# First version of a two-layer ViT tower as one raw five-engine kernel with hand-placed semaphores and hardware loops over two token halves

A Trainium2 kernel in raw Bass, reviewed for correctness before it was run.

## The reference

~~~python
import numpy as np
import jax
import jax.numpy as jnp
def _softmax(x, axis=-1):
    return jax.nn.softmax(x, axis=axis)
def _gelu(x):
    return jax.nn.gelu(x, approximate=True)
def _silu(x):
    return jax.nn.silu(x)
def _sigmoid(x):
    return jax.nn.sigmoid(x)
def _layernorm(x, axis=-1, eps=1e-05):
    m = jnp.mean(x, axis=axis, keepdims=True)
    v = jnp.var(x, axis=axis, keepdims=True)
    return (x - m) / jnp.sqrt(v + eps)
def _scatter_add(tgt, idx, src, axis=0):
    return tgt.at[idx].add(src)
def _segment_sum(src, seg, n):
    return jax.ops.segment_sum(src, seg, n)
kernel_name = 'mk_vit_tower_d2_tok_img1024_r4_13e01c'
def setup_inputs(seed: int=0):
    np.random.seed(seed)
    _w = jnp.asarray
    def _rec_inputs():
        import jax
        import jax.numpy as jnp
        _rk = jax.random.key(seed)
        x = -0.000222058 + 0.999998 * jax.random.normal(jax.random.fold_in(_rk, 1), (64, 3, 64, 64), jnp.float32)
        return x
    x = _rec_inputs()
    def _L0_tok_setup():
        import jax, jax.numpy as jnp
        import numpy as np
        IMG, PS, C, OUT = (64, 16, 3, 256)
        NP = IMG // PS
        IN_FEAT = C * PS * PS
        key = jax.random.key(seed)
        k1, k2, k3, k4 = jax.random.split(key, 4)
        x = jax.random.normal(k1, (128, C, IMG, IMG), dtype=jnp.float32)
        W = jax.random.normal(k2, (OUT, IN_FEAT), dtype=jnp.float32) / np.sqrt(IN_FEAT)
        b = jax.random.normal(k3, (OUT,), dtype=jnp.float32) * 0.01
        pos_emb = jax.random.normal(k4, (NP * NP, OUT), dtype=jnp.float32)
        return {'x': x, 'W': W, 'b': b, 'pos_emb': pos_emb}
    _L0_tok_all = _L0_tok_setup()
    _L0_tok_in = {k: v for k, v in _L0_tok_all.items() if k in ('W', 'b', 'pos_emb')}
    del _L0_tok_all
    def _L0_attn_setup():
        import jax, jax.numpy as jnp
        import numpy as np
        import math
        N_HEADS, D_HEAD, D_MODEL = (16, 64, 256)
        B, S = (4, 512)
        NEG_MASK = -100000.0
        key = jax.random.key(seed)
        ks = jax.random.split(key, 9)
        bound = math.sqrt(6.0 / (D_MODEL + D_HEAD))
        def w(k):
            return jax.random.uniform(k, (N_HEADS, D_MODEL, D_HEAD), jnp.float32, -bound, bound)
        return {'x': jax.random.normal(ks[0], (B, S, D_MODEL), jnp.float32), 'Q_w': w(ks[1]), 'Q_b': jnp.zeros((N_HEADS, D_HEAD), jnp.float32), 'K_w': w(ks[2]), 'K_b': jnp.zeros((N_HEADS, D_HEAD), jnp.float32), 'V_w': w(ks[3]), 'V_b': jnp.zeros((N_HEADS, D_HEAD), jnp.float32), 'O_w': jax.random.uniform(ks[4], (N_HEADS, D_HEAD, D_MODEL), jnp.float32, -bound, bound), 'O_b': jnp.zeros((D_MODEL,), jnp.float32)}
    _L0_attn_all = _L0_attn_setup()
    _L0_attn_in = {k: v for k, v in _L0_attn_all.items() if k in ('Q_w', 'Q_b', 'K_w', 'K_b', 'V_w', 'V_b', 'O_w', 'O_b')}
    del _L0_attn_all
    def _L0_ffn_setup():
        import jax, jax.numpy as jnp
        import numpy as np
        EXP_W, MAN_W = (4, 3)
        EXP_MAC, MAN_MAC = (5, 10)
        B, S, D = (8, 512, 256)
        H = 4 * D
        def float_quantize(x, exp, man):
            bias = 2 ** (exp - 1) - 1
            min_exp = 1 - bias
            max_val = (2.0 - 2.0 ** (-man)) * 2.0 ** bias
            ax = jnp.abs(x)
            e = jnp.floor(jnp.log2(jnp.where(ax > 0, ax, 1.0)))
            e = jnp.maximum(e, float(min_exp))
            scale = jnp.exp2(e - man)
            q = jnp.round(x / scale) * scale
            q = jnp.where(jnp.abs(q) > max_val, jnp.sign(x) * jnp.inf, q)
            return jnp.where(ax == 0, x, q)
        key = jax.random.key(seed)
        k = jax.random.split(key, 5)
        return {'x': jax.random.normal(k[0], (B, S, D), dtype=jnp.float32), 'w1': jax.random.normal(k[1], (H, D), dtype=jnp.float32) * 0.02, 'b1': jax.random.normal(k[2], (H,), dtype=jnp.float32) * 0.02, 'w2': jax.random.normal(k[3], (D, H), dtype=jnp.float32) * 0.02, 'b2': jax.random.normal(k[4], (D,), dtype=jnp.float32) * 0.02}
    _L0_ffn_all = _L0_ffn_setup()
    _L0_ffn_in = {k: v for k, v in _L0_ffn_all.items() if k in ('w1', 'b1', 'w2', 'b2')}
    del _L0_ffn_all
    def _L1_attn_setup():
        import jax, jax.numpy as jnp
        import numpy as np
        B, L, E, H, D = (4, 512, 256, 16, 64)
        def alibi_matrix(n, n_heads, causal=True):
            idx = jnp.arange(n, dtype=jnp.float32)
            dists = -jnp.abs(idx[None, :] - idx[:, None])
            slopes = 2.0 ** (-jnp.linspace(1.0, 8.0, n_heads, dtype=jnp.float32))
            alibi = slopes[:, None, None] * dists[None, :, :]
            if causal:
                causal_ok = idx[:, None] >= idx[None, :]
                alibi = jnp.where(causal_ok[None, :, :], alibi, -jnp.inf)
            return alibi[None]
        key = jax.random.key(seed)
        k1, k2, k3 = jax.random.split(key, 3)
        X = jax.random.normal(k1, (B, L, E), dtype=jnp.float32)
        s_in = 1.0 / np.sqrt(E)
        s_hd = 1.0 / np.sqrt(H * D)
        W_qkv = jax.random.uniform(k2, (E, H * 3 * D), jnp.float32, -s_in, s_in)
        b_qkv = jnp.zeros((H * 3 * D,), jnp.float32)
        W_out = jax.random.uniform(k3, (H * D, E), jnp.float32, -s_hd, s_hd)
        b_out = jnp.zeros((E,), jnp.float32)
        return {'X': X, 'W_qkv': W_qkv, 'b_qkv': b_qkv, 'W_out': W_out, 'b_out': b_out}
    _L1_attn_all = _L1_attn_setup()
    _L1_attn_in = {k: v for k, v in _L1_attn_all.items() if k in ('W_qkv', 'b_qkv', 'W_out', 'b_out')}
    del _L1_attn_all
    def _L1_ffn_setup():
        import jax, jax.numpy as jnp
        import numpy as np
        INT8_MAX = 127.0
        def _absmax_scale(x, axes):
            amax = jnp.max(jnp.abs(x), axis=axes, keepdims=True)
            return jnp.maximum(amax, 1e-12) / INT8_MAX
        key = jax.random.key(seed)
        k1, k2 = jax.random.split(key)
        lhs = jax.random.normal(k1, (4, 2048, 256), dtype=jnp.float32)
        rhs = jax.random.normal(k2, (256, 256), dtype=jnp.float32)
        return {'lhs': lhs, 'rhs': rhs}
    _L1_ffn_all = _L1_ffn_setup()
    _L1_ffn_in = {k: v for k, v in _L1_ffn_all.items() if k in ('rhs',)}
    del _L1_ffn_all
    return {'x': x, 'L0_tok_W': _L0_tok_in['W'], 'L0_tok_b': _L0_tok_in['b'], 'L0_tok_pos_emb': _L0_tok_in['pos_emb'], 'L0_attn_Q_w': _L0_attn_in['Q_w'], 'L0_attn_Q_b': _L0_attn_in['Q_b'], 'L0_attn_K_w': _L0_attn_in['K_w'], 'L0_attn_K_b': _L0_attn_in['K_b'], 'L0_attn_V_w': _L0_attn_in['V_w'], 'L0_attn_V_b': _L0_attn_in['V_b'], 'L0_attn_O_w': _L0_attn_in['O_w'], 'L0_attn_O_b': _L0_attn_in['O_b'], 'L0_ffn_w1': _L0_ffn_in['w1'], 'L0_ffn_b1': _L0_ffn_in['b1'], 'L0_ffn_w2': _L0_ffn_in['w2'], 'L0_ffn_b2': _L0_ffn_in['b2'], 'L1_attn_W_qkv': _L1_attn_in['W_qkv'], 'L1_attn_b_qkv': _L1_attn_in['b_qkv'], 'L1_attn_W_out': _L1_attn_in['W_out'], 'L1_attn_b_out': _L1_attn_in['b_out'], 'L1_ffn_rhs': _L1_ffn_in['rhs']}
def reference(x, L0_tok_W, L0_tok_b, L0_tok_pos_emb, L0_attn_Q_w, L0_attn_Q_b, L0_attn_K_w, L0_attn_K_b, L0_attn_V_w, L0_attn_V_b, L0_attn_O_w, L0_attn_O_b, L0_ffn_w1, L0_ffn_b1, L0_ffn_w2, L0_ffn_b2, L1_attn_W_qkv, L1_attn_b_qkv, L1_attn_W_out, L1_attn_b_out, L1_ffn_rhs):
    import jax
    import jax.numpy as jnp
    def _L0_tok_ref(x, W, b, pos_emb):
        import jax, jax.numpy as jnp
        import numpy as np
        IMG, PS, C, OUT = (64, 16, 3, 256)
        NP = IMG // PS
        IN_FEAT = C * PS * PS
        B = x.shape[0]
        p = x.reshape(B, C, NP, PS, NP, PS).transpose(0, 1, 2, 4, 3, 5)
        p = p.transpose(0, 2, 3, 1, 4, 5)
        p = p.reshape(B, NP * NP, IN_FEAT)
        out = jnp.einsum('bnf,of->bno', p, W) + b + pos_emb
        return out
    def _L0_attn_ref(x, Q_w, Q_b, K_w, K_b, V_w, V_b, O_w, O_b):
        import jax, jax.numpy as jnp
        import numpy as np
        import math
        N_HEADS, D_HEAD, D_MODEL = (16, 64, 256)
        B, S = (4, 512)
        NEG_MASK = -100000.0
        q = jnp.einsum('bpm,hmd->bphd', x, Q_w) + Q_b
        k = jnp.einsum('bpm,hmd->bphd', x, K_w) + K_b
        v = jnp.einsum('bpm,hmd->bphd', x, V_w) + V_b
        logits = jnp.einsum('bqhd,bkhd->bhqk', q, k) / math.sqrt(D_HEAD)
        s = logits.shape[-1]
        causal = jnp.triu(jnp.ones((s, s), dtype=bool), k=1)
        logits = jnp.where(causal, NEG_MASK, logits)
        scores = jax.nn.softmax(logits, axis=-1)
        attn = jnp.einsum('bhqk,bkhd->bqhd', scores, v)
        return jnp.einsum('bqhd,hdm->bqm', attn, O_w) + O_b
    def _L0_ffn_ref(x, w1, b1, w2, b2):
        import jax, jax.numpy as jnp
        import numpy as np
        EXP_W, MAN_W = (4, 3)
        EXP_MAC, MAN_MAC = (5, 10)
        B, S, D = (8, 512, 256)
        H = 4 * D
        def float_quantize(x, exp, man):
            bias = 2 ** (exp - 1) - 1
            min_exp = 1 - bias
            max_val = (2.0 - 2.0 ** (-man)) * 2.0 ** bias
            ax = jnp.abs(x)
            e = jnp.floor(jnp.log2(jnp.where(ax > 0, ax, 1.0)))
            e = jnp.maximum(e, float(min_exp))
            scale = jnp.exp2(e - man)
            q = jnp.round(x / scale) * scale
            q = jnp.where(jnp.abs(q) > max_val, jnp.sign(x) * jnp.inf, q)
            return jnp.where(ax == 0, x, q)
        h = jax.nn.relu(jnp.einsum('bsd,hd->bsh', x, w1) + b1)
        hq = float_quantize(h, EXP_W, MAN_W)
        wq = float_quantize(w2, EXP_W, MAN_W)
        bq = float_quantize(b2, EXP_MAC, MAN_MAC)
        out = jnp.einsum('bsh,dh->bsd', hq, wq) + bq
        out = float_quantize(out, EXP_MAC, MAN_MAC)
        return out
    def _L1_attn_ref(X, W_qkv, b_qkv, W_out, b_out):
        import jax, jax.numpy as jnp
        import numpy as np
        B, L, E, H, D = (4, 512, 256, 16, 64)
        def alibi_matrix(n, n_heads, causal=True):
            idx = jnp.arange(n, dtype=jnp.float32)
            dists = -jnp.abs(idx[None, :] - idx[:, None])
            slopes = 2.0 ** (-jnp.linspace(1.0, 8.0, n_heads, dtype=jnp.float32))
            alibi = slopes[:, None, None] * dists[None, :, :]
            if causal:
                causal_ok = idx[:, None] >= idx[None, :]
                alibi = jnp.where(causal_ok[None, :, :], alibi, -jnp.inf)
            return alibi[None]
        b, l, _ = X.shape
        qkv = X @ W_qkv + b_qkv
        qkv = qkv.reshape(b, l, H, 3, D)
        Q, K, V = (qkv[..., 0, :], qkv[..., 1, :], qkv[..., 2, :])
        scale = D ** 0.5
        alibi = alibi_matrix(l, H, causal=True)
        scores = jnp.einsum('bqhd,bkhd->bhqk', Q, K) / scale + alibi
        weights = jax.nn.softmax(scores, axis=-1)
        attn = jnp.einsum('bhqk,bkhd->bqhd', weights, V)
        attn = attn.reshape(b, l, H * D)
        return attn @ W_out + b_out
    def _L1_ffn_ref(lhs, rhs):
        import jax, jax.numpy as jnp
        import numpy as np
        INT8_MAX = 127.0
        def _absmax_scale(x, axes):
            amax = jnp.max(jnp.abs(x), axis=axes, keepdims=True)
            return jnp.maximum(amax, 1e-12) / INT8_MAX
        lhs_scale = _absmax_scale(lhs, (2,))
        rhs_scale = _absmax_scale(rhs, (0,))
        q_lhs = jnp.clip(jnp.round(lhs / lhs_scale), -INT8_MAX, INT8_MAX).astype(jnp.int8)
        q_rhs = jnp.clip(jnp.round(rhs / rhs_scale), -INT8_MAX, INT8_MAX).astype(jnp.int8)
        acc = jax.lax.dot_general(q_lhs, q_rhs, (((2,), (0,)), ((), ())), preferred_element_type=jnp.int32)
        return acc.astype(jnp.float32) * lhs_scale * rhs_scale
    h = _L0_tok_ref(x, L0_tok_W, L0_tok_b, L0_tok_pos_emb)
    h = h + _L0_attn_ref(_layernorm(h, axis=-1), L0_attn_Q_w, L0_attn_Q_b, L0_attn_K_w, L0_attn_K_b, L0_attn_V_w, L0_attn_V_b, L0_attn_O_w, L0_attn_O_b)
    h = h + _L0_ffn_ref(_layernorm(h, axis=-1), L0_ffn_w1, L0_ffn_b1, L0_ffn_w2, L0_ffn_b2)
    h = h + _L1_attn_ref(_layernorm(h, axis=-1), L1_attn_W_qkv, L1_attn_b_qkv, L1_attn_W_out, L1_attn_b_out)
    h = h + _L1_ffn_ref(_layernorm(h, axis=-1), L1_ffn_rhs)
    return h
_drawn_inputs = setup_inputs
def setup_inputs(seed=0):
    import zlib
    import numpy as np
    out = dict(_drawn_inputs(seed))
    spreads = {'L0_attn_Q_b': (0.0, 0.1),
     'L0_attn_K_b': (0.0, 0.8),
     'L0_attn_V_b': (0.0, 0.1),
     'L0_attn_O_b': (0.0, 0.1),
     'L1_attn_b_qkv': (0.0, 0.317),
     'L1_attn_b_out': (0.0, 0.1)}
    factors = {'L0_tok_b': 4.118, 'L0_ffn_b1': 7.534, 'L0_ffn_b2': 5.248}
    for name, (base, spread) in spreads.items():
        noise = np.random.default_rng([zlib.crc32(name.encode()), seed]).standard_normal(out[name].shape)
        drawn = base * np.exp(spread * noise) if base else spread * noise
        out[name] = jnp.asarray(drawn.astype(out[name].dtype))
    for name, factor in factors.items():
        out[name] = (out[name] * factor).astype(out[name].dtype)
    return out
~~~

## The kernel

A first version; none has passed the check yet.

The kernel keeps all 1024 tokens on chip. It runs patch embedding, causal attention, an fp8 MLP, ALiBi attention and an int8 matmul, with the middle three stages looping over two halves of 512 tokens. PE fills a ring of four PSUM banks emptied by ScalarE and a ring of two double-bank slots emptied by VectorE. GpSimd computes the layernorm power and adds the output biases. Attention scores are cut to 32-wide diagonal windows, and counting semaphores with per-trip offsets order all the work.

~~~python
from contextlib import ExitStack
import numpy as np
import concourse.bass as bass
from concourse import mybir
ALU = mybir.AluOpType
ACT = mybir.ActivationFunctionType
AX = mybir.AxisListType
F32 = mybir.dt.float32
BF16 = mybir.dt.bfloat16
FP16 = mybir.dt.float16
FP8 = mybir.dt.float8e4
P = 128
IMAGES, PATCHES, D, HEADS, DH = 64, 16, 256, 16, 64
TOKENS = IMAGES * PATCHES
TILES = TOKENS // P
HALVES = 2
HT = TILES // HALVES
HALF = HT * P
KD = D // P
FEAT = 3 * 16 * 16
KF = FEAT // P
PAIRS = HEADS // 2
QUADS = HEADS // 4
HDIM = HEADS * DH
FFN = 4 * D
KH = FFN // P
WIN = 32
GROUPS = P // WIN
UNIT = 4 * HT
EPS = 1e-5
NEG_MASK = -100000.0
FAR = -3.0e38
INT8_MAX = 127.0
MAGIC = 1.5 * 2.0 ** 23
A_SETUP = 4
A_FIRST = HT
QK_AT = [0, 8, 14, 20]
V_AT = [4, 24]
T_AT = 28
AV_AT = [12, 18, 32, 34]
A_ATTN = 36
A_FFN = KH + HT
A_BASE = [A_SETUP + A_FIRST]
for uses in (A_ATTN, A_FFN, A_ATTN):
    A_BASE.append(A_BASE[-1] + HALVES * uses)
D_ATTN = PAIRS + HT // 2
D_OUT = HT // 2
D_BASE = [HALVES * D_OUT]
for uses in (D_ATTN, D_OUT, D_ATTN):
    D_BASE.append(D_BASE[-1] + HALVES * uses)
A_RING, D_RING = 4, 2
def build(nc, t):
    with ExitStack() as ctx:
        def sb(name, shape, dt=F32):
            return ctx.enter_context(nc.sbuf_tensor(name, shape, dt))
        def sem(name):
            return ctx.enter_context(nc.semaphore(name))
        patches = sb("patches", [P, KF, TOKENS])
        tok_w = sb("tok_w", [P, KF, D])
        tok_bias = sb("tok_bias", [P, D])
        pos = sb("pos", [P, D])
        wqkv = [sb(f"wqkv{l}", [P, KD, 3 * HDIM]) for l in range(2)]
        wo = [sb(f"wo{l}", [P, PAIRS, D]) for l in range(2)]
        bqkv = [sb(f"bqkv{l}", [P, 3 * PAIRS]) for l in range(2)]
        bq8 = [sb(f"bq8_{l}", [P, PAIRS]) for l in range(2)]
        bo = [sb(f"bo{l}", [P, D]) for l in range(2)]
        w1 = sb("w1", [P, KD, FFN])
        b1 = sb("b1", [P, KH])
        w2 = sb("w2", [P, KH, D])
        w2q = sb("w2q", [P, KH, D], FP8)
        b2 = sb("b2", [P, D])
        b2q = sb("b2q", [P, D], FP16)
        keep = sb("keep", [P, WIN])
        masked = sb("masked", [P, WIN])
        alibi = sb("alibi", [P, HEADS, WIN])
        ident = sb("ident", [P, P])
        identb = sb("identb", [P, P], BF16)
        ones = sb("ones", [P, P])
        h = sb("h", [P, TILES, D])
        xn = sb("xn", [P, HT, D])
        xt = sb("xt", [P, KD, HALF])
        qt = sb("qt", [P, 2, 2, HALF])
        kt = sb("kt", [P, 2, 2, HALF])
        v = sb("v", [P, 2, HT, HDIM // 2])
        ot = patches[:, 0:PAIRS * HALF // TOKENS, :].rearrange("p k (a n) -> p (k a) n", n=HALF)
        S = sb("S", [P, 2, UNIT, WIN])
        pt = sb("pt", [P, 2, UNIT, P])
        rowmax = sb("rowmax", [P, UNIT])
        rowsum = sb("rowsum", [P, UNIT])
        rinv = sb("rinv", [P, UNIT])
        hq = sb("hq", [P, KH, HALF], FP8)
        o16 = sb("o16", [P, 2, D], FP16)
        stats = sb("stats", [P, HT, 6])
        mv = sb("mv", [P, TILES, 2])
        veps = sb("veps", [P, HT])
        mhalf = sb("mhalf", [P, HT])
        rstd = sb("rstd", [P, TILES])
        rT = sb("rT", [P, KD, D])
        rmax = sb("rmax", [P, KD])
        rscale = sb("rscale", [P, KD])
        rrec = sb("rrec", [P, KD])
        rqT = sb("rqT", [P, KD, D], BF16)
        rdiag = sb("rdiag", [P, KD, P])
        rq = sb("rq", [P, KD, D], BF16)
        rsb = sb("rsb", [P, D])
        amax = sb("amax", [P, HT])
        tscale = sb("tscale", [P, HT])
        trec = sb("trec", [P, HT])
        xq = sb("xq", [P, HT, D], BF16)
        xqT = sb("xqT", [P, KD, HALF], BF16)
        scaled = sb("scaled", [P, 2, D])
        y = patches[:, KF - 1, :].rearrange("p (i d) -> p i d", d=D)
        abank = [ctx.enter_context(nc.psum_tensor(f"abank{i}", [P, 512], F32)) for i in range(A_RING)]
        dslot = [ctx.enter_context(nc.psum_tensor(f"dslot{i}", [P, 2, 512], F32)) for i in range(D_RING)]
        act_full = sem("act_full")
        act_emptied = sem("act_emptied")
        dve_full = sem("dve_full")
        dve_emptied = sem("dve_emptied")
        dve_step = sem("dve_step")
        shifted = sem("shifted")
        exped = sem("exped")
        pt_ready = sem("pt_ready")
        xn_ready = sem("xn_ready")
        xq_ready = sem("xq_ready")
        var_ready = sem("var_ready")
        rstd_ready = sem("rstd_ready")
        h_biased = sem("h_biased")
        y_ready = sem("y_ready")
        y_out = sem("y_out")
        pool_step = sem("pool_step")
        consts = sem("consts")
        setup = sem("setup")
        rq_ready = sem("rq_ready")
        tokb_ready = sem("tokb_ready")
        loaded = {}
        loads = [
            ("rT", rT[:, :, :], t["rT"]), ("tok_w", tok_w[:, :, :], t["tok_w"]),
            ("patches0", patches[:, :, 0:HALF], t["patches"][:, :, 0:HALF]),
            ("tok_bias", tok_bias[:, :], t["tok_bias"]), ("pos", pos[:, :], t["pos"]),
            ("patches1", patches[:, :, HALF:TOKENS], t["patches"][:, :, HALF:TOKENS]),
            ("bqkv0", bqkv[0][:, :], t["bqkv0"]), ("wqkv0", wqkv[0][:, :, :], t["wqkv0"]),
            ("keep", keep[:, :], t["keep"]), ("masked", masked[:, :], t["masked"]),
            ("bo0", bo[0][:, :], t["bo0"]), ("wo0", wo[0][:, :, :], t["wo0"]),
            ("w2", w2[:, :, :], t["w2"]), ("b2", b2[:, :], t["b2"]),
            ("w1", w1[:, :, :], t["w1"]), ("b1", b1[:, :], t["b1"]),
            ("bqkv1", bqkv[1][:, :], t["bqkv1"]), ("wqkv1", wqkv[1][:, :, :], t["wqkv1"]),
            ("alibi", alibi[:, :, :], t["alibi"]),
            ("bo1", bo[1][:, :], t["bo1"]), ("wo1", wo[1][:, :, :], t["wo1"]),
        ]
        for name, _, _ in loads:
            loaded[name] = sem("ld_" + name)
        block = ctx.enter_context(nc.Block())
        @block.sync
        def _(sp):
            for name, dst, src in loads:
                sp.dma_start(dst, src).then_inc(loaded[name], 16)
            out = t["out"].rearrange("(t p) d -> p t d", p=P)
            for i in range(TILES // 2):
                sp.wait_ge(y_ready, 2 * i + 2)
                at = (2 * i) % HT
                sp.dma_start(out[:, 2 * i:2 * i + 2, :], y[:, at:at + 2, :]).then_inc(y_out, 16)
            sp.wait_ge(y_out, 16 * (TILES // 2))
        @block.gpsimd
        def _(pool):
            pool.memset(ident[:, :], 0.0).then_inc(pool_step, 1)
            pool.wait_ge(pool_step, 1)
            pool.affine_select(out=ident[:, :], in_=ident[:, :], compare_op=ALU.not_equal, fill=1.0, base=0,
                               pattern=[[-1, P]], channel_multiplier=1).then_inc(pool_step, 1)
            pool.wait_ge(pool_step, 2)
            pool.tensor_copy(identb[:, :], ident[:, :]).then_inc(consts, 1)
            pool.memset(ones[:, :], 1.0).then_inc(consts, 1)
            pool.memset(mhalf[:, :], -0.5).then_inc(consts, 1)
            pool.memset(pt[:, 0, :, :], 0.0).then_inc(consts, 1)
            pool.memset(pt[:, 1, :, :], 0.0).then_inc(consts, 1)
            pool.wait_ge(loaded["tok_bias"], 16)
            pool.wait_ge(loaded["pos"], 16)
            pool.tensor_tensor(tok_bias[:, :], tok_bias[:, :], pos[:, :], ALU.add).then_inc(tokb_ready, 1)
            pool.wait_ge(consts, 3)
            def power(k, half):
                pool.wait_ge(var_ready, k + 1)
                pool.tensor_tensor(rstd[:, bass.ds(half * HT, HT)], veps[:, :], mhalf[:, :], ALU.pow)\
                    .then_inc(rstd_ready, 1)
            def attention(layer, stage):
                pool.wait_ge(loaded[f"bo{layer}"], 16)
                with pool.Fori(0, HALVES) as half:
                    pool.wait_ge(xn_ready, half + (2 * stage + 1))
                    for i in range(HT):
                        at = h[:, bass.ds(half * HT + i, 1), :]
                        last = pool.tensor_tensor(at, at, bo[layer][:, :].rearrange("p (a d) -> p a d", a=1),
                                                  ALU.add)
                    last.then_inc(h_biased, 1)
                    power(half + (2 * stage + 2), half)
            for half in range(HALVES):
                power(half, half)
            attention(0, 0)
            with pool.Fori(0, HALVES) as half:
                power(half + 4, half)
            attention(1, 2)
        @block.tensor
        def _(pe):
            def a_use(n, at):
                if not (isinstance(n, int) and n < A_RING):
                    pe.wait_ge(act_emptied, n + (1 - A_RING))
                return abank[at % A_RING]
            def d_use(n, at):
                if not (isinstance(n, int) and n < D_RING):
                    pe.wait_ge(dve_emptied, n + (1 - D_RING))
                return dslot[at % D_RING]
            def transposes(n, at):
                for i in range(HT):
                    bank = a_use(n + i, at + i)
                    for k in range(KD):
                        mm = pe.transpose(bank[:, k * P:(k + 1) * P], xn[:, i, k * P:(k + 1) * P], ident[:, :])
                    mm.then_inc(act_full, 1)
            pe.wait_ge(consts, 2)
            pe.wait_ge(rq_ready, 2)
            for k in range(KD):
                bank = a_use(k, k)[:, 0:D // 2].bitcast(BF16)
                for c in range(KD):
                    mm = pe.transpose(bank[:, c * P:(c + 1) * P], rqT[:, c, k * P:(k + 1) * P], identb[:, :])
                mm.then_inc(act_full, 1)
            for c in range(KD):
                pe.matmul(a_use(KD + c, KD + c)[:, 0:P], ones[:, :], rdiag[:, c, :], start=True, stop=True)\
                    .then_inc(act_full, 1)
            pe.wait_ge(loaded["tok_w"], 16)
            for half in range(HALVES):
                pe.wait_ge(loaded[f"patches{half}"], 16)
                for s in range(D_OUT):
                    slot = d_use(half * D_OUT + s, s)
                    for e in range(2):
                        i = half * HT + 2 * s + e
                        for k in range(KF):
                            mm = pe.matmul(slot[:, e, 0:D], patches[:, k, i * P:(i + 1) * P], tok_w[:, k, :],
                                           start=(k == 0), stop=(k == KF - 1))
                    mm.then_inc(dve_full, 1)
            pe.wait_ge(xn_ready, 1)
            transposes(A_SETUP, A_SETUP)
            def attention(layer, stage):
                pe.wait_ge(loaded[f"wqkv{layer}"], 16)
                pe.wait_ge(loaded[f"wo{layer}"], 16)
                w, wout = wqkv[layer], wo[layer]
                with pe.Fori(0, HALVES) as half:
                    a0 = half * A_ATTN + A_BASE[stage]
                    d0 = half * D_ATTN + D_BASE[stage]
                    def project_qk(q):
                        at = QK_AT[q]
                        for j in range(2):
                            for which in range(2):
                                bank = a_use(a0 + at, at)
                                col = which * HDIM + (2 * q + j) * P
                                for k in range(KD):
                                    mm = pe.matmul(bank[:, :], w[:, k, col:col + P], xt[:, k, :],
                                                   start=(k == 0), stop=(k == KD - 1))
                                mm.then_inc(act_full, 1)
                                at += 1
                    def project_v(c):
                        for i in range(HT):
                            at = V_AT[c] + i
                            bank = a_use(a0 + at, at)
                            col = 2 * HDIM + c * (HDIM // 2)
                            for k in range(KD):
                                mm = pe.matmul(bank[:, :], xt[:, k, i * P:(i + 1) * P],
                                               w[:, k, col:col + HDIM // 2], start=(k == 0), stop=(k == KD - 1))
                            mm.then_inc(act_full, 1)
                    def scores(q):
                        pe.wait_ge(act_emptied, a0 + (QK_AT[q] + 4))
                        for j in range(2):
                            slot = d_use(d0 + (2 * q + j), j)
                            for e in range(2):
                                lo = e * DH
                                for i in range(HT):
                                    cols = slice(i * P, (i + 1) * P)
                                    mm = pe.matmul(slot[:, e, cols], qt[lo:lo + DH, q % 2, j, cols],
                                                   kt[lo:lo + DH, q % 2, j, cols], start=True, stop=True)
                            mm.then_inc(dve_full, 1)
                    def attend(q):
                        pe.wait_ge(act_emptied, a0 + (V_AT[q // 2] + HT))
                        pe.wait_ge(pt_ready, half * QUADS + ((stage // 2) * HALVES * QUADS + q + 1))
                        for j in range(2):
                            at = AV_AT[q] + j
                            bank = a_use(a0 + at, at)
                            for e in range(2):
                                head = (4 * q + 2 * j + e) % (HEADS // 2)
                                for i in range(HT):
                                    mm = pe.matmul(bank[e * DH:(e + 1) * DH, i * P:(i + 1) * P],
                                                   v[:, q // 2, i, head * DH:(head + 1) * DH],
                                                   pt[:, q % 2, (2 * j + e) * HT + i, :], start=True, stop=True)
                            mm.then_inc(act_full, 1)
                    pe.wait_ge(act_emptied, a0)
                    project_qk(0)
                    project_v(0)
                    scores(0)
                    for q in range(1, QUADS):
                        project_qk(q)
                        scores(q)
                        if q < QUADS - 1:
                            attend(q - 1)
                    project_v(1)
                    pe.wait_ge(xn_ready, half + (2 * stage + 2))
                    transposes(a0 + T_AT, T_AT)
                    attend(2)
                    attend(3)
                    pe.wait_ge(act_emptied, a0 + A_ATTN)
                    for s in range(D_OUT):
                        slot = d_use(d0 + (PAIRS + s), s)
                        for e in range(2):
                            i = 2 * s + e
                            for k in range(PAIRS):
                                mm = pe.matmul(slot[:, e, 0:D], ot[:, k, i * P:(i + 1) * P], wout[:, k, :],
                                               start=(k == 0), stop=(k == PAIRS - 1))
                        mm.then_inc(dve_full, 1)
            def mlp(stage):
                pe.wait_ge(loaded["w1"], 16)
                pe.wait_ge(setup, 1)
                with pe.Fori(0, HALVES) as half:
                    a0 = half * A_FFN + A_BASE[stage]
                    d0 = half * D_OUT + D_BASE[stage]
                    pe.wait_ge(act_emptied, a0)
                    for f in range(KH):
                        bank = a_use(a0 + f, f)
                        for k in range(KD):
                            mm = pe.matmul(bank[:, :], w1[:, k, f * P:(f + 1) * P], xt[:, k, :],
                                           start=(k == 0), stop=(k == KD - 1))
                        mm.then_inc(act_full, 1)
                    pe.wait_ge(xn_ready, half + (2 * stage + 2))
                    transposes(a0 + KH, KH)
                    pe.wait_ge(act_emptied, a0 + KH)
                    for s in range(D_OUT):
                        slot = d_use(d0 + s, s)
                        for e in range(2):
                            i = 2 * s + e
                            for f in range(KH):
                                mm = pe.matmul(slot[:, e, 0:D], hq[:, f, i * P:(i + 1) * P], w2q[:, f, :],
                                               start=(f == 0), stop=(f == KH - 1))
                        mm.then_inc(dve_full, 1)
            attention(0, 0)
            mlp(1)
            attention(1, 2)
            for half in range(HALVES):
                a0 = A_BASE[3] + half * HT
                pe.wait_ge(xq_ready, half + 1)
                for i in range(HT):
                    bank = a_use(a0 + i, i)[:, 0:D // 2].bitcast(BF16)
                    for k in range(KD):
                        mm = pe.transpose(bank[:, k * P:(k + 1) * P], xq[:, i, k * P:(k + 1) * P], identb[:, :])
                    mm.then_inc(act_full, 1)
                for s in range(D_OUT):
                    slot = d_use(D_BASE[3] + half * D_OUT + s, s)
                    pe.wait_ge(act_emptied, a0 + 2 * s + 2)
                    for e in range(2):
                        i = 2 * s + e
                        for k in range(KD):
                            mm = pe.matmul(slot[:, e, 0:D], xqT[:, k, i * P:(i + 1) * P], rq[:, k, :],
                                           start=(k == 0), stop=(k == KD - 1))
                    mm.then_inc(dve_full, 1)
        @block.scalar
        def _(act):
            def empty(n, at, dst, func=ACT.Copy, cols=None, **kw):
                act.wait_ge(act_full, n + 1)
                src = abank[at % A_RING][:, :] if cols is None else cols(abank[at % A_RING])
                act.activation(dst, src, func, **kw).then_inc(act_emptied, 1)
            def empty_transposes(n, at):
                for i in range(HT):
                    empty(n + i, at + i, xt[:, :, i * P:(i + 1) * P],
                          cols=lambda bank: bank[:, 0:D].rearrange("p (k n) -> p k n", k=KD))
            for k in range(KD):
                empty(k, k, rq[:, k, :], cols=lambda bank: bank[:, 0:D // 2].bitcast(BF16))
            for c in range(KD):
                empty(KD + c, KD + c, rsb[:, c * P:(c + 1) * P], cols=lambda bank: bank[:, 0:P])
            empty_transposes(A_SETUP, A_SETUP)
            def attention(layer, stage):
                act.wait_ge(loaded[f"bqkv{layer}"], 16)
                act.wait_ge(setup, 2 + layer)
                with act.Fori(0, HALVES) as half:
                    a0 = half * A_ATTN + A_BASE[stage]
                    def empty_qk(q, j):
                        pair, at = 2 * q + j, QK_AT[q] + 2 * j
                        empty(a0 + at, at, qt[:, q % 2, j, :], ACT.Identity,
                              bias=bq8[layer][:, pair:pair + 1], scale=DH ** -0.5)
                        empty(a0 + (at + 1), at + 1, kt[:, q % 2, j, :], ACT.Identity,
                              bias=bqkv[layer][:, PAIRS + pair:PAIRS + pair + 1])
                    def empty_v(c):
                        for i in range(HT):
                            at = V_AT[c] + i
                            empty(a0 + at, at, v[:, c, i, :])
                    def exp(q):
                        act.wait_ge(shifted, half * QUADS + ((stage // 2) * HALVES * QUADS + q + 1))
                        act.activation(S[:, q % 2, :, :], S[:, q % 2, :, :], ACT.Exp).then_inc(exped, 1)
                    def empty_o(q):
                        for j in range(2):
                            pair, at = 2 * q + j, AV_AT[q] + j
                            empty(a0 + at, at, ot[:, pair, :], ACT.Identity,
                                  bias=bqkv[layer][:, 2 * PAIRS + pair:2 * PAIRS + pair + 1])
                    empty_qk(0, 0)
                    empty_qk(0, 1)
                    empty_v(0)
                    for q in range(1, QUADS):
                        empty_qk(q, 0)
                        exp(q - 1)
                        empty_qk(q, 1)
                        if q < QUADS - 1:
                            empty_o(q - 1)
                    empty_v(1)
                    exp(3)
                    empty_transposes(a0 + T_AT, T_AT)
                    empty_o(2)
                    empty_o(3)
            attention(0, 0)
            act.wait_ge(loaded["b1"], 16)
            with act.Fori(0, HALVES) as half:
                a0 = half * A_FFN + A_BASE[1]
                for f in range(KH):
                    empty(a0 + f, f, hq[:, f, :], ACT.Relu, bias=b1[:, f:f + 1], saturate=False)
                empty_transposes(a0 + KH, KH)
            attention(1, 2)
            for half in range(HALVES):
                a0 = A_BASE[3] + half * HT
                for i in range(HT):
                    empty(a0 + i, i, xqT[:, :, i * P:(i + 1) * P],
                          cols=lambda bank: bank[:, 0:D // 2].bitcast(BF16).rearrange("p (k n) -> p k n", k=KD))
        @block.vector
        def _(dve):
            done = [0, 0]
            def step(ins):
                done[1] += 1
                ins.then_inc(dve_step, 1)
            def settle(off=0):
                dve.wait_ge(dve_step, off + (done[0] + done[1]))
            dve.wait_ge(loaded["rT"], 16)
            step(dve.tensor_reduce(rmax[:, :], rT[:, :, :], AX.X, ALU.max, apply_absolute_value=True))
            settle()
            step(dve.tensor_scalar(rscale[:, :], rmax[:, :], 1e-12, 1.0 / INT8_MAX, ALU.max, ALU.mult))
            settle()
            step(dve.reciprocal(rrec[:, :], rscale[:, :]))
            settle()
            for c in range(KD):
                step(dve.tensor_scalar(rT[:, c, :], rT[:, c, :], rrec[:, c:c + 1], MAGIC, ALU.mult, ALU.add))
            settle()
            step(dve.tensor_scalar(rT[:, :, :], rT[:, :, :], MAGIC + INT8_MAX, MAGIC - INT8_MAX,
                                   ALU.min, ALU.max))
            settle()
            dve.tensor_scalar(rqT[:, :, :], rT[:, :, :], MAGIC, None, ALU.subtract).then_inc(rq_ready, 1)
            dve.wait_ge(consts, 1)
            for c in range(KD):
                last = dve.tensor_scalar(rdiag[:, c, :], ident[:, :], rscale[:, c:c + 1], None, ALU.mult)
            last.then_inc(rq_ready, 1)
            def statistics(half):
                settle(off_of[0])
                for i in range(HT):
                    step(dve.bn_stats(stats[:, i, :], h[:, bass.ds(half * HT + i, 1), :]))
                settle(off_of[0])
                for i in range(HT):
                    step(dve.bn_aggr(mv[:, bass.ds(half * HT + i, 1), :], stats[:, i, :]))
                settle(off_of[0])
                dve.tensor_scalar(veps[:, :], mv[:, bass.ds(half * HT, HT), 1:2], EPS, None, ALU.add)\
                    .then_inc(var_ready, 1)
            def normalise(k, half):
                dve.wait_ge(rstd_ready, k + 1)
                for i in range(HT):
                    last = dve.tensor_scalar(xn[:, i, :], h[:, bass.ds(half * HT + i, 1), :],
                                             mv[:, bass.ds(half * HT + i, 1), 0:1],
                                             rstd[:, bass.ds(half * HT + i, 1)], ALU.subtract, ALU.mult)
                last.then_inc(xn_ready, 1)
            off_of = [0]
            dve.wait_ge(tokb_ready, 1)
            for half in range(HALVES):
                for s in range(D_OUT):
                    dve.wait_ge(dve_full, half * D_OUT + s + 1)
                    for e in range(2):
                        ins = dve.tensor_tensor(h[:, half * HT + 2 * s + e, :], dslot[s][:, e, 0:D],
                                                tok_bias[:, :], ALU.add)
                        if e == 0:
                            step(ins)
                    ins.then_inc(dve_emptied, 1)
                dve.wait_ge(dve_emptied, (half + 1) * D_OUT)
                statistics(half)
                if half == 0:
                    normalise(0, 0)
            dve.wait_ge(loaded["w2"], 16)
            dve.tensor_copy(w2q[:, :, :], w2[:, :, :], saturate=False).then_inc(setup, 1)
            for layer in range(2):
                dve.wait_ge(loaded[f"bqkv{layer}"], 16)
                dve.tensor_scalar(bq8[layer][:, :], bqkv[layer][:, 0:PAIRS], DH ** -0.5, None, ALU.mult)\
                    .then_inc(setup, 1)
            dve.wait_ge(loaded["b2"], 16)
            dve.tensor_copy(b2q[:, :], b2[:, :]).then_inc(setup, 1)
            def attention(layer, stage, steps):
                done[0] += done[1]
                done[1] = 0
                if layer == 0:
                    dve.wait_ge(loaded["keep"], 16)
                    dve.wait_ge(loaded["masked"], 16)
                    dve.wait_ge(consts, 5)
                else:
                    dve.wait_ge(loaded["alibi"], 16)
                with dve.Fori(0, HALVES) as half:
                    a0 = half * A_ATTN + A_BASE[stage]
                    d0 = half * D_ATTN + D_BASE[stage]
                    off = half * steps
                    off_of[0] = off
                    def softmax_shift(q):
                        s = S[:, q % 2, :, :]
                        for j in range(2):
                            dve.wait_ge(dve_full, d0 + (2 * q + j + 1))
                            for g in range(GROUPS):
                                rows = slice(g * WIN, (g + 1) * WIN)
                                src = dslot[j][rows, :, :].rearrange("p e (i k) -> p e i k", k=P)[:, :, :, rows]
                                dst = S[rows, q % 2, j * 2 * HT:(j + 1) * 2 * HT, :]\
                                    .rearrange("p (e i) k -> p e i k", e=2)
                                if layer == 0:
                                    m = keep[rows, :].rearrange("p (e i k) -> p e i k", e=1, i=1)\
                                        .broadcast_to([WIN, 2, HT, WIN])
                                else:
                                    head = 4 * q + 2 * j
                                    m = alibi[rows, head:head + 2, :].rearrange("p e (i k) -> p e i k", i=1)\
                                        .broadcast_to([WIN, 2, HT, WIN])
                                ins = dve.tensor_tensor(dst, src, m, ALU.mult if layer == 0 else ALU.add)
                                if g < GROUPS - 1:
                                    step(ins)
                            ins.then_inc(dve_emptied, 1)
                        dve.wait_ge(dve_emptied, d0 + (2 * q + 2))
                        if layer == 0:
                            settle(off)
                            m = masked[:, :].rearrange("p (u k) -> p u k", u=1).broadcast_to([P, UNIT, WIN])
                            step(dve.tensor_tensor(s, s, m, ALU.add))
                        settle(off)
                        step(dve.tensor_reduce(rowmax[:, :], s, AX.X, ALU.max))
                        settle(off)
                        m = rowmax[:, :].rearrange("p (u k) -> p u k", k=1).broadcast_to([P, UNIT, WIN])
                        dve.tensor_tensor(s, s, m, ALU.subtract).then_inc(shifted, 1)
                    def softmax_finish(q):
                        unit = half * QUADS + ((stage // 2) * HALVES * QUADS + q + 1)
                        s = S[:, q % 2, :, :]
                        dve.wait_ge(exped, unit)
                        step(dve.tensor_reduce(rowsum[:, :], s, AX.X, ALU.add))
                        settle(off)
                        step(dve.reciprocal(rinv[:, :], rowsum[:, :]))
                        settle(off)
                        m = rinv[:, :].rearrange("p (u k) -> p u k", k=1).broadcast_to([P, UNIT, WIN])
                        step(dve.tensor_tensor(s, s, m, ALU.mult))
                        settle(off)
                        reader = AV_AT[q - 2] if q >= 2 else AV_AT[q + 2] - A_ATTN
                        dve.wait_ge(act_full, a0 + (reader + 2))
                        for g in range(GROUPS):
                            rows = slice(g * WIN, (g + 1) * WIN)
                            last = dve.transpose(pt[rows, q % 2, :, rows], S[rows, q % 2, :, :])
                        last.then_inc(pt_ready, 1)
                    for q in range(QUADS):
                        softmax_shift(q)
                        softmax_finish(q)
                        if q == 1:
                            normalise(half + (2 * stage + 1), 1 - half)
                    dve.wait_ge(h_biased, half + (layer * HALVES + 1))
                    for s in range(D_OUT):
                        dve.wait_ge(dve_full, d0 + (PAIRS + s + 1))
                        for e in range(2):
                            at = h[:, bass.ds(half * HT + 2 * s + e, 1), :]
                            ins = dve.tensor_tensor(at, dslot[s][:, e:e + 1, 0:D], at, ALU.add)
                            if e == 0:
                                step(ins)
                        ins.then_inc(dve_emptied, 1)
                    dve.wait_ge(dve_emptied, d0 + D_ATTN)
                    statistics(half)
                assert done[1] == steps, done
                done[1] *= HALVES
            attention(0, 0, QUADS * 11 + 2 + 2 * HT)
            MLP_STEPS = 2 * HT + 2 * HT + 2
            done[0] += done[1]
            done[1] = 0
            dve.wait_ge(setup, 4)
            with dve.Fori(0, HALVES) as half:
                off_of[0] = half * MLP_STEPS
                d0 = half * D_OUT + D_BASE[1]
                normalise(half + 3, 1 - half)
                for s in range(D_OUT):
                    dve.wait_ge(dve_full, d0 + (s + 1))
                    for e in range(2):
                        ins = dve.tensor_tensor(o16[:, e, :], dslot[s][:, e, 0:D], b2q[:, :], ALU.add)
                        step(ins) if e == 0 else ins.then_inc(dve_emptied, 1)
                    dve.wait_ge(dve_emptied, d0 + (s + 1))
                    settle(off_of[0])
                    for e in range(2):
                        at = h[:, bass.ds(half * HT + 2 * s + e, 1), :]
                        step(dve.tensor_tensor(at, at, o16[:, e:e + 1, :], ALU.add))
                    settle(off_of[0])
                statistics(half)
            assert done[1] == 3 * 2 + 2 * HT, done
            done[1] *= HALVES
            attention(1, 2, QUADS * 10 + 2 + 2 * HT)
            off_of[0] = 0
            for half in range(HALVES):
                if half == 1:
                    dve.wait_ge(act_full, A_BASE[3] + HT)
                    normalise(7, 1)
                dve.wait_ge(xn_ready, 7 + half)
                step(dve.tensor_reduce(amax[:, :], xn[:, :, :], AX.X, ALU.max, apply_absolute_value=True))
                settle()
                step(dve.tensor_scalar(tscale[:, :], amax[:, :], 1e-12, 1.0 / INT8_MAX, ALU.max, ALU.mult))
                settle()
                step(dve.reciprocal(trec[:, :], tscale[:, :]))
                settle()
                for i in range(HT):
                    step(dve.tensor_scalar(xn[:, i, :], xn[:, i, :], trec[:, i:i + 1], MAGIC,
                                           ALU.mult, ALU.add))
                settle()
                step(dve.tensor_scalar(xn[:, :, :], xn[:, :, :], MAGIC + INT8_MAX, MAGIC - INT8_MAX,
                                       ALU.min, ALU.max))
                settle()
                dve.tensor_scalar(xq[:, :, :], xn[:, :, :], MAGIC, None, ALU.subtract).then_inc(xq_ready, 1)
                if half == 0:
                    dve.wait_ge(act_emptied, A_SETUP)
                for s in range(D_OUT):
                    n = D_BASE[3] + half * D_OUT + s
                    dve.wait_ge(dve_full, n + 1)
                    for e in range(2):
                        ins = dve.scalar_tensor_tensor(out=scaled[:, e, :], in0=dslot[s][:, e, 0:D],
                                                       scalar=tscale[:, 2 * s + e:2 * s + e + 1],
                                                       in1=rsb[:, :], op0=ALU.mult, op1=ALU.mult)
                        step(ins) if e == 0 else ins.then_inc(dve_emptied, 1)
                    dve.wait_ge(dve_emptied, n + 1)
                    settle()
                    if half == 1:
                        dve.wait_ge(y_out, 16 * (s + 1))
                    for e in range(2):
                        i = 2 * s + e
                        ins = dve.tensor_tensor(y[:, i, :], scaled[:, e, :], h[:, half * HT + i, :], ALU.add)
                        ins.then_inc(y_ready, 1)
                    if s == 0 or half == 0:
                        dve.wait_ge(y_ready, half * HT + 2 * s + 2)
def kernel(**inputs):
    import concourse.bacc as bacc
    from concourse.bass_utils import run_bass_kernel_spmd
    x = {k: np.asarray(a) for k, a in inputs.items()}
    def chunks(w):
        return w.reshape(-1, P, w.shape[1]).transpose(1, 0, 2)
    def rows(b):
        return np.broadcast_to(b.reshape(1, -1), (P, b.size))
    def columns(b):
        return b.reshape(-1, P).T
    img = x["x"].reshape(IMAGES, 3, 4, 16, 4, 16)
    arrays = {
        "patches": chunks(img.transpose(1, 3, 5, 0, 2, 4).reshape(FEAT, TOKENS)),
        "tok_w": chunks(x["L0_tok_W"].T),
        "tok_bias": rows(x["L0_tok_b"]),
        "pos": np.tile(x["L0_tok_pos_emb"], (P // PATCHES, 1)),
    }
    l0 = [x[f"L0_attn_{n}_w"].transpose(1, 0, 2).reshape(D, HDIM) for n in "QKV"]
    arrays["wqkv0"] = chunks(np.concatenate(l0, axis=1))
    arrays["bqkv0"] = columns(np.concatenate([x[f"L0_attn_{n}_b"].reshape(-1) for n in "QKV"]))
    arrays["wo0"] = chunks(x["L0_attn_O_w"].reshape(HDIM, D))
    arrays["bo0"] = rows(x["L0_attn_O_b"])
    l1 = x["L1_attn_W_qkv"].reshape(D, HEADS, 3, DH).transpose(0, 2, 1, 3).reshape(D, 3 * HDIM)
    arrays["wqkv1"] = chunks(l1)
    arrays["bqkv1"] = columns(x["L1_attn_b_qkv"].reshape(HEADS, 3, DH).transpose(1, 0, 2).reshape(-1))
    arrays["wo1"] = chunks(x["L1_attn_W_out"])
    arrays["bo1"] = rows(x["L1_attn_b_out"])
    arrays["w1"] = chunks(x["L0_ffn_w1"].T)
    arrays["b1"] = columns(x["L0_ffn_b1"])
    arrays["w2"] = chunks(x["L0_ffn_w2"].T)
    arrays["b2"] = rows(x["L0_ffn_b2"])
    arrays["rT"] = chunks(x["L1_ffn_rhs"].T)
    f32 = np.float32
    q, k = np.arange(P)[:, None] % WIN, np.arange(WIN)[None, :]
    same, causal = q // PATCHES == k // PATCHES, q >= k
    arrays["keep"] = (same & causal).astype(f32)
    arrays["masked"] = np.where(same, np.where(causal, f32(0), f32(NEG_MASK)), f32(FAR))
    slopes = f32(2) ** (-np.linspace(1.0, 8.0, HEADS, dtype=f32))
    distance = -np.abs(q - k).astype(f32)
    arrays["alibi"] = np.where((same & causal)[:, None, :], slopes[None, :, None] * distance[:, None, :], f32(FAR))
    arrays = {n: np.ascontiguousarray(a) for n, a in arrays.items()}
    nc = bacc.Bacc("TRN2", target_bir_lowering=False, num_devices=1)
    t = {n: nc.dram_tensor(n + "_dram", a.shape, mybir.dt.from_np(a.dtype), kind="ExternalInput").ap()
         for n, a in arrays.items()}
    t["out"] = nc.dram_tensor("out_dram", (TOKENS, D), F32, kind="ExternalOutput").ap()
    build(nc, t)
    r = run_bass_kernel_spmd(nc, [{n + "_dram": a for n, a in arrays.items()}], core_ids=[0])
    return r.results[0]["out_dram"].reshape(IMAGES, PATCHES, D)
~~~

## The check

The check is the build for the chip, then a run in the instruction-level simulator with its race detector on. The run must end, and the outputs must be finite and agree with the reference within bounds. The ways it can end:

A. it passes
B. a data race: two accesses to the same memory (SBUF, PSUM or DRAM) that nothing orders, a PSUM bank conflict among them
C. a semaphore race: a wait that different increments can meet, or an increment or clear that is not ordered with a wait and can change what the wait sees
D. deadlock or hang: instructions wait on each other for ever, whether the build finds the cycle, the simulator stops, or the run times out
E. NaN or inf turns up in an output or on the way
F. wrong values: finite, but they differ from the reference by more than the check allows
G. a read of memory that was never written or still holds another tile's data, or an access out of bounds
H. the build refuses the kernel: no space, an operand or instruction that the hardware rules do not allow, or a check of the builder such as low-precision accumulation
I. the chip stops the program with an error

## The review, before the run

**Space.** The SBUF tensors sum to about 211,700 bytes per partition. The Trainium skill's SBUF page gives about 208 KiB usable (212,992), so they fit narrowly. PSUM is 4 `abank` banks plus 2 × 2 `dslot` banks, exactly eight.

**A ring.** `A_BASE` is [8, 80, 104, 176], and every trip base is a multiple of 4, so `at % A_RING` names the right bank. PE's issue order in attention (0–3, 4–7, 8–11, 12–13, 14–17, 18–19, 20–23, 24–27, 28–31, 32–35) equals ScalarE's emptying order. Safe.

**D ring.** `D_BASE` is [4, 24, 28, 48], all even. Each attention trip gives 8 + 2 increments of `dve_full` and `dve_emptied`. Safe.

**Buffers used again.**
- `qt`, `kt`, `v`, `xt`, `hq` and `ot`: ScalarE rewrites them only after an `act_full` that PE raises behind the earlier readers.
- `pt`: guarded by `dve.wait_ge(act_full, a0 + (reader + 2))`. For q = 0 the value is a0 − 2, which covers `attend(2)` of the previous trip.
- `S`: ordered by `shifted` and `exped`.
- `veps`: every rewrite follows a `rstd_ready` wait in `normalise`.
- `xn`: each rewrite follows a `dve_full` raised after PE's transposes.
- `h`: GpSimd adds the bias after `xn_ready`, and VectorE adds the residual after `h_biased`.

**Layernorm counts.** `var_ready` and `rstd_ready` reach 8 each, and `xn_ready` runs 1, 2–3, 4–5, 6–7, 8. All waits on them match.

**Numerics and layout.** Heads map as 4q + 2j + e in scores, ALiBi and `attend`. The V bias moved to `empty_o` is exact because weights sum to one. FAR = −3e38 stays finite and its exponential is 0. The fp8, fp16 and magic-number roundings follow the reference. `pt` is zeroed before its diagonal blocks are written. No unwritten read found.

**VectorE's own step counter.** `settle(off)` waits for `dve_step >= off + done[0] + done[1]`. Inside a loop, `off` must be the trip index times the number of `step` calls in one trip.
- Attention 0: 4 × 11 + 2 + 8 = 54. The argument is 54, and `assert done[1] == steps` ties the two together.
- Attention 1: 4 × 10 + 2 + 8 = 50. The argument is 50.
- MLP: each `s` has one `step` on the first `o16` add and two on the residual adds, so 3 × 2 = 6. `statistics` adds 4 `bn_stats` and 4 `bn_aggr`. That makes 14 per trip.

The offset there is `MLP_STEPS = 2 * HT + 2 * HT + 2`, which is 18. The assertion is `assert done[1] == 3 * 2 + 2 * HT`, which is 14. It checks the real count and never looks at `MLP_STEPS`, so the build does not object.

On trip 0, `off_of[0]` is 0 and every wait is met. On trip 1, `normalise(half + 3, 1 - half)` passes, and the two `o16` adds raise `dve_step` once and `dve_emptied` once. `settle(off_of[0])` then waits for `done[0] + 18 + 1`. The counter stands at `done[0] + 14 + 1`.

Only VectorE increments `dve_step`, and it is the engine waiting, so the missing four never come. GpSimd then stalls on `var_ready`, PE later on `xn_ready` or `dve_emptied`, ScalarE on `act_full` and SP on `y_ready`. Nothing recovers. This line deserves the least trust.

**A later doubt.** The output DMAs share `y_out`, and `dve.wait_ge(y_out, 16 * (s + 1))` can run with two of them in flight. The Trainium skill's DMA page says increments from two such transfers can together meet the wait, and calls for one semaphore per in-flight slot. That is a semaphore race, but it lies in the last stage, which is never reached.

**Residual build risk.** Shape mixes such as `bn_stats` on a [P, 1, 256] view, GpSimd `pow` and `saturate=False` could be refused. Nothing shown says so.

Chances: A 2%, B 3%, C 4%, D 82%, E 1%, F 2%, G 1%, H 4%, I 1%.

Forecast: D

## The result

The version deadlocked.

~~~text
DeadlockException: Deadlock detected!
simulate(): machine quiescent with 38 timeline(s) still parked — deadlock:
  core 0 I-1557: parked on SemWait { wait: SyncWait { sync_type: semaphore, id: 100, ant_name: Some("act_full"), wait_mode: sem_ge_reg, wait_value: None, wait_reg: Some("Activation_tmp_1554") }, receive_overhead_ns: 8 }
  core 0 I-1559: parked on DeviceAcquire { device: Engine { engine: Activation, component: WAIT_STAGE }, role: OTHER, parts: DeviceParts { mask: 65535, mode: 0 } }
  core 0 I-2820: parked on SemWait { wait: SyncWait { sync_type: semaphore, id: 110, ant_name: Some("var_ready"), wait_mode: sem_ge_reg, wait_value: None, wait_reg: Some("Pool_tmp_163") }, receive_overhead_ns: 8 }
  core 0 I-2872: parked on SemWait { wait: SyncWait { sync_type: semaphore, id: 104, ant_name: Some("dve_step"), wait_mode: sem_ge_reg, wait_value: None, wait_reg: Some("DVE_tmp_2254") }, receive_overhead_ns: 11 }
  core 0 I-74: parked on SemWait { wait: SyncWait { sync_type: semaphore, id: 113, ant_name: Some("y_ready"), wait_mode: sem_ge_imm, wait_value: Some(2), wait_reg: None }, receive_overhead_ns: 0 }
  core 0 I-885: parked on DeviceAcquire { device: Engine { engine: PE, component: WAIT_STAGE }, role: OTHER, parts: DeviceParts { mask: 65535, mode: 0 } }
  core 0 I-885: parked on SemWait { wait: SyncWait { sync_type: semaphore, id: 103, ant_name: Some("dve_emptied"), wait_mode: sem_ge_reg, wait_value: None, wait_reg: Some("PE_tmp_882") }, receive_overhead_ns: 29 }
  core 0 I-886: parked on DeviceAcquire { device: Engine { engine: PE, component: WAIT_STAGE }, role: OTHER, parts: DeviceParts { mask: 65535, mode: 0 } }
  core 0 I-887: parked on DeviceAcquire { device: Engine { engine: PE, component: WAIT_STAGE }, role: OTHER, parts: DeviceParts { mask: 65535, mode: 0 } }
  core 0 I-888: parked on DeviceAcquire { device: Engine { engine: PE, component: WAIT_STAGE }, role: OTHER, parts: DeviceParts { mask: 65535, mode: 0 } }
  core 0 I-889: parked on DeviceAcquire { device: Engine { engine: PE, component: WAIT_STAGE }, role: OTHER, parts: DeviceParts { mask: 65535, mode: 0 } }
  core 0 I-890: parked on DeviceAcquire { device: Engine { engine: PE, component: WAIT_STAGE }, role: OTHER, parts: DeviceParts { mask: 65535, mode: 0 } }
  core 0 I-891: parked on DeviceAcquire { device: Engine { engine: PE, component: WAIT_STAGE }, role: OTHER, parts: DeviceParts { mask: 65535, mode: 0 } }
  core 0 I-892: parked on DeviceAcquire { device: Engine { engine: PE, component: WAIT_STAGE }, role: OTHER, parts: DeviceParts { mask: 65535, mode: 0 } }
[cut]
~~~

## The repair

A later version passed the same check. Against the failing version:

~~~diff
--- before.py
+++ after.py
@@ -109,7 +109,7 @@
         xq = sb("xq", [P, HT, D], BF16)
         xqT = sb("xqT", [P, KD, HALF], BF16)
         scaled = sb("scaled", [P, 2, D])
-        y = patches[:, KF - 1, :].rearrange("p (i d) -> p i d", d=D)
+        y = patches[:, KF - 2:KF, :].rearrange("p k (i d) -> p (k i) d", d=D)
         abank = [ctx.enter_context(nc.psum_tensor(f"abank{i}", [P, 512], F32)) for i in range(A_RING)]
         dslot = [ctx.enter_context(nc.psum_tensor(f"dslot{i}", [P, 2, 512], F32)) for i in range(D_RING)]
         act_full = sem("act_full")
@@ -157,8 +157,7 @@
             out = t["out"].rearrange("(t p) d -> p t d", p=P)
             for i in range(TILES // 2):
                 sp.wait_ge(y_ready, 2 * i + 2)
-                at = (2 * i) % HT
-                sp.dma_start(out[:, 2 * i:2 * i + 2, :], y[:, at:at + 2, :]).then_inc(y_out, 16)
+                sp.dma_start(out[:, 2 * i:2 * i + 2, :], y[:, 2 * i:2 * i + 2, :]).then_inc(y_out, 16)
             sp.wait_ge(y_out, 16 * (TILES // 2))
         @block.gpsimd
         def _(pool):
@@ -564,7 +563,7 @@
                 assert done[1] == steps, done
                 done[1] *= HALVES
             attention(0, 0, QUADS * 11 + 2 + 2 * HT)
-            MLP_STEPS = 2 * HT + 2 * HT + 2
+            MLP_STEPS = 3 * D_OUT + 2 * HT
             done[0] += done[1]
             done[1] = 0
             dve.wait_ge(setup, 4)
@@ -584,7 +583,7 @@
                         step(dve.tensor_tensor(at, at, o16[:, e:e + 1, :], ALU.add))
                     settle(off_of[0])
                 statistics(half)
-            assert done[1] == 3 * 2 + 2 * HT, done
+            assert done[1] == MLP_STEPS, done
             done[1] *= HALVES
             attention(1, 2, QUADS * 10 + 2 + 2 * HT)
             off_of[0] = 0
@@ -619,11 +618,9 @@
                         step(ins) if e == 0 else ins.then_inc(dve_emptied, 1)
                     dve.wait_ge(dve_emptied, n + 1)
                     settle()
-                    if half == 1:
-                        dve.wait_ge(y_out, 16 * (s + 1))
                     for e in range(2):
-                        i = 2 * s + e
-                        ins = dve.tensor_tensor(y[:, i, :], scaled[:, e, :], h[:, half * HT + i, :], ALU.add)
+                        i = half * HT + 2 * s + e
+                        ins = dve.tensor_tensor(y[:, i, :], scaled[:, e, :], h[:, i, :], ALU.add)
                         ins.then_inc(y_ready, 1)
                     if s == 0 or half == 0:
                         dve.wait_ge(y_ready, half * HT + 2 * s + 2)
~~~

## Which parts matter

Each of these was run through the same check:

- the repair without its part at lines 587 to 587 (from `assert done[1] == 3 * 2 + 2 * HT, done`) of the failing version: passed the check
- only the part of the repair at lines 160 to 161 (from `at = (2 * i) % HT`) of the failing version: was refused by the build ("IndexError: slice (Some(4), Some(6), None) for dimension 1 is out of range [0, 4] for [128, 4, 256] /   line 674, in kernel: build(nc, t) /   line 153, in build: @block.sync")
- only the part of the repair at lines 567 to 567 (from `MLP_STEPS = 2 * HT + 2 * HT + 2`) of the failing version: failed with a semaphore race ("SemaphoreRace: DVE (I-2786) waits for semaphore $114 y_out >= 16, which can be met by SP (I-74) (incremented it to 16) and also by SP (I-76) (incremented it to 32): on hardware the wait may pass after either.")
- only the part of the repair at lines 587 to 587 (from `assert done[1] == 3 * 2 + 2 * HT, done`) of the failing version: was refused by the build ("AssertionError: [134, 14] /   line 675, in kernel: build(nc, t) /   line 421, in build: @block.vector")
- only the part of the repair at lines 622 to 626 (from `if half == 1:`) of the failing version: was refused by the build ("IndexError: index 4 for dimension 1 is out of range [0, 4) for [128, 4, 256]. Note bass does not support negative indexing. /   line 673, in kernel: build(nc, t) /   line 421, in build: @block.vector")
- the repair without its part at lines 112 to 112 (from `y = patches[:, KF - 1, :].rearrange("p (i d) -> p i d", d=D)`) of the failing version: was refused by the build ("IndexError: slice (Some(4), Some(6), None) for dimension 1 is out of range [0, 4] for [128, 4, 256] /   line 672, in kernel: build(nc, t) /   line 153, in build: @block.sync")

## Why

**The arithmetic.** `settle(off_of[0])` waits until `dve_step` reaches `off + done[0] + done[1]`. In the MLP loop `off_of[0] = half * MLP_STEPS`, so `MLP_STEPS` must equal the `step` calls of one trip.

Each of the two `s` passes makes one step on the first `o16` add and two on the residual adds, which is 6. `statistics` adds 4 `bn_stats` and 4 `bn_aggr`. A trip therefore makes 14 steps. `MLP_STEPS = 2 * HT + 2 * HT + 2` is 18.

The assertion `done[1] == 3 * 2 + 2 * HT` compares the true count with 14 and never reads `MLP_STEPS`, so the build accepts the mismatch. One partial run prints `[134, 14]`, which gives `done[0]` = 134 and confirms 14 steps per trip.

**Order of events.** On trip 0 the offset is 0 and every wait is met; the counter ends at 148. On trip 1, `normalise` passes and the two `o16` adds of s = 0 raise `dve_step` to 149 and `dve_emptied` to 27. The next `settle` asks for 134 + 18 + 1 = 153.

In VectorE's code order, the increments that could raise `dve_step` further all stand after this wait: the residual adds, s = 1, `statistics` and the stages after the loop. No other engine increments `dve_step`. VectorE waits for itself.

**The other parked engines.**
- GpSimd needs `var_ready` at 6 on the second trip of `power(half + 4, half)`. That increment ends VectorE's `statistics`, so the count stays at 5.
- PE has finished the MLP and entered the second attention. In `scores(0)`, slot 0 needs `dve_emptied` at 27 and passes. Slot 1 needs 28, which VectorE gives only at s = 1.
- In PE's code `project_qk(1)` stands after `scores(0)`, so ScalarE's `empty_qk(1, 0)` waits on `act_full` for a bank that PE has not filled.
- SP waits for `y_ready` at 2, which the last stage would give.

**Which lines repair it.** `MLP_STEPS = 3 * D_OUT + 2 * HT` is 14 and removes the deadlock. Applied alone, it let the run reach the last stage, which then failed with a semaphore race on `y_out`. It is a cure, because the wait now names the value that the increments reach.

The new assertion `assert done[1] == MLP_STEPS, done` is not needed: the repair without it passed. Alone, it refuses the faulty constant at build time.

**The second fault.** The parts at lines 112, 160 to 161 and 622 to 626 have nothing to do with the deadlock. They belong to the race that it hid. `y` held four tiles, and in half 1 VectorE waited `y_out >= 16 * (s + 1)` before writing a tile again, while two output DMAs could both be raising `y_out`.

The repair gives `y` eight tiles in `patches[:, KF - 2:KF, :]`, clear of `ot`, which uses chunks 0 to 3. No tile is reused and the wait goes. SP's final wait needs all four DMAs. This too is a cure. The three parts go together: line 112 left out, or either of the others alone, was refused with an index error.

**Not settled.** The lines shown print no value for the register waits, the one on `dve_step` among them, and the log is cut, so the trip and the number 153 come from counting, not from the tool.

## On a chip

The fault would hang a chip too: the code gives `dve_step` four increments too few for the wait, whatever the timing, and the Trainium skill's page on debugging hangs lists unsatisfiable semaphore waits first among the kernel-level causes. No run on a chip is shown.

## The review in hindsight

The review named the right letter and the right line. What decided it was counting the `step` calls of one MLP trip (6 + 8 = 14) and setting that beside `MLP_STEPS`, instead of accepting the assertion below it. The review noticed that the assertion "checks the real count and never looks at `MLP_STEPS`", whereas in attention `assert done[1] == steps` ties the offset to the count.

Its doubt about `y_out` was also right. It called it a semaphore race that could not yet be reached, and the run with only line 567 changed reported exactly that.

One step was left loose: "PE later on `xn_ready` or `dve_emptied`". Counting would have closed it. `xn_ready` reaches 5 on trip 1, so PE clears the MLP and stops at `dve_emptied` 28 in the next attention. The build risks it kept open at 4% came to nothing, since the repaired version builds with those instructions unchanged.

## What to carry to other kernels

Where a loop's semaphore targets use a per-trip offset, count the increments in one trip and compare them with that offset. An offset that is too large can pass trip 0 and hang on trip 1, as here. See that any assertion compares the count with the very name the offset uses; one that writes the number out by hand does not check the offset. After a deadlock is cured, review what lies behind it, for instance a wait on one semaphore that two DMAs in flight both raise.
